# A change to a kernel

A Trainium2 kernel in raw Bass. Each change is traced through the code before it is run; then its result is given, and at the end why.

## The inputs

From the reference program:

~~~python
kernel_name = 'mk_seq_postln_d4_jaxref_r8_10c649'
~~~

The reference program's inputs, by name, type and shape:

~~~text
L0_attn_x: float32 [2, 512, 256]
L0_attn_wq: float32 [256, 256]
L0_attn_wk: float32 [256, 256]
L0_attn_wv: float32 [256, 256]
L0_attn_wu: float32 [256, 256]
L0_attn_wo: float32 [256, 256]
L0_ffn_Wg: float32 [8, 256, 256]
L0_ffn_Wu: float32 [8, 256, 256]
L0_ffn_Wd: float32 [8, 256, 256]
L0_ffn_Ga: float32 [2, 256, 64]
L0_ffn_Gb: float32 [2, 64, 256]
L0_ffn_Ua: float32 [2, 256, 64]
L0_ffn_Ub: float32 [2, 64, 256]
L0_ffn_Da: float32 [2, 256, 64]
L0_ffn_Db: float32 [2, 64, 256]
L0_ffn_Wr: float32 [256, 8]
L0_ffn_temperature: float32 [1]
L1_attn_w_q: float32 [256, 2048]
L1_attn_w_kv: float32 [256, 1024]
L1_attn_w_dense: float32 [2048, 256]
L1_ffn_wg: float32 [32, 256]
L1_ffn_w1: float32 [32, 256, 96]
L1_ffn_v1: float32 [32, 256, 96]
L1_ffn_w2: float32 [32, 96, 256]
L2_attn_W_kvD: float32 [64, 256]
L2_attn_W_qD: float32 [64, 256]
L2_attn_W_kU: float32 [128, 64]
L2_attn_W_vU: float32 [256, 64]
L2_attn_W_qU: float32 [128, 64]
L2_attn_W_rk: float32 [128, 256]
L2_attn_W_rq: float32 [128, 64]
L2_attn_W_o: float32 [256, 256]
L2_ffn_w_up_q: int32 [1024, 256]
L2_ffn_w_up_scale: float32 [1024, 4]
L2_ffn_b_up: float32 [1024]
L2_ffn_w_up_lora_a: float32 [256, 16]
L2_ffn_w_up_lora_b: float32 [16, 1024]
L2_ffn_w_down_q: int32 [256, 1024]
L2_ffn_w_down_scale: float32 [256, 16]
L2_ffn_b_down: float32 [256]
L2_ffn_w_down_lora_a: float32 [1024, 16]
L2_ffn_w_down_lora_b: float32 [16, 256]
L3_attn_Wq: float32 [256, 2048]
L3_attn_Wk: float32 [256, 2048]
L3_attn_Wv: float32 [256, 2048]
L3_attn_Wo: float32 [2048, 256]
L3_attn_lambda_q1: float32 [64]
L3_attn_lambda_k1: float32 [64]
L3_attn_lambda_q2: float32 [64]
L3_attn_lambda_k2: float32 [64]
L3_attn_gn_weight: float32 [2048]
L3_attn_gn_bias: float32 [2048]
L3_ffn_w1: float32 [704, 256]
L3_ffn_w2: float32 [704, 256]
L3_ffn_w3: float32 [256, 704]
~~~

## The kernel

This version passes the check below. Parts that the changes do not touch are left out, as marked.

~~~python
import math
from contextlib import ExitStack
import concourse.bass as bass
from concourse import mybir
P = 128
F32 = mybir.dt.float32
BF16 = mybir.dt.bfloat16
I32 = mybir.dt.int32
F32R = mybir.dt.float32r
ALU = mybir.AluOpType
ACT = mybir.ActivationFunctionType
AX = mybir.AxisListType
D = 256
NT = 8
T = NT * P
DC = D // P
BATCH = 2
SEQ = T // BATCH
HALF = 512
QT = SEQ // P
# ... lines 21 to 26 left out
    def __init__(self, sem, base=0):
        self.sem, self.base, self.n = sem, base, 0
# ... lines 29 to 37 left out
class Stage:
    def __init__(self, nc, name):
        self.nc, self.name, self.stack = nc, name, ExitStack()
    def __enter__(self):
        self.stack.__enter__()
# ... lines 43 to 54 stand in the diff
        return self.nc.alloc_semaphore(f"{self.name}_{name}")
# ... lines 56 to 69 left out
            turn(n - 2 + slot, slot, False, True)
# ... lines 71 to 80 stand in the diff
        self.nc, self.env, self.out, self.whole, self.projected = nc, env, out, whole, projected
        self.parts, self.carried = parts, carried
        self.added = None if carried else st.sem("added")
        self.bank = env.bank[first_bank:first_bank + 4]
# ... lines 85 to 91 left out
        self.transposed, self.high_copied, self.whole_copied, self.feat_copied, self.stored = (
            st.sem(n) for n in ("transposed", "high_copied", "whole_copied", "feat_copied", "stored"))
# ... lines 94 to 99 stand in the diff
        by_vector = sum(t in self.VECTOR_TILES for t in range(tiles))
        if by_vector:
            eng.wait_ge(self.normed, by_vector)
        eng.wait_ge(self.normed_act, tiles - by_vector)
    def vector(self, dve):
        nc, env, x_tok = self.nc, self.env, self.env.x_tok
# ... lines 106 to 148 left out
        nc, env, x_tok = self.nc, self.env, self.env.x_tok
# ... lines 150 to 179 left out
    def tensor(self, pe, waiting=True):
        if self.out is None:
            for half in range(2):
                if half and waiting:
                    keep_busy(self.nc, self.env, self.bank[3], 6)
                self.wait_normed(pe, 4 * half + 4)
                for c in range(DC):
                    for i in range(4):
# ... lines 188 to 194 stand in the diff
            for q in range(NT // 2):
                self.wait_normed(sp, 2 * q + 2)
# ... lines 197 to 203 stand in the diff
        h_hi, h_lo = (st.sb(f"h_{n}", [P, SLOTS, T], F32R) for n in ("hi", "lo"))
        if not exact_w:
            w_hi, w_lo = (st.sb(f"w_{n}", [P, SLOTS, D], F32R) for n in ("hi", "lo"))
        h_high, w_high, h_split, w_split, used = (st.sem(n) for n in ("h_high", "w_high", "h_split", "w_split", "used"))
        projected = st.sem("projected")
# ... lines 209 to 215 stand in the diff
        @block.tensor
        def _(pe):
            def product(k, t):
                tok, slot, stop = slice(t * P, (t + 1) * P), k % SLOTS, t % 2 == 1 and k == nk - 1
                if exact_w:
                    nc.tensor.matmul(close.acc(t), h_hi[:, slot, tok], w[:, k], start=False, stop=False)
# ... lines 222 to 228 stand in the diff
            for k in range(nk - TAIL):
                if not exact_w:
# ... lines 231 to 255 left out
        def _(dve):
            for k in range(nk):
                wait_slot(dve, k)
                for half in range(2):
                    dve.wait_ge(h_high, 2 * k + half + 1)
                    nc.vector.tensor_tensor(h_lo[:, k % SLOTS, half_cols(half)], hidden[:, k, half_cols(half)],
                                            h_hi[:, k % SLOTS, half_cols(half)].bitcast(F32), ALU.subtract).then_inc(h_split, 1)
# ... lines 263 to 268 stand in the diff
                    nc.scalar.activation(w_hi[:, k % SLOTS], w[:, k, :], ACT.Copy).then_inc(w_high, 1)
                for half in range(2):
                    nc.scalar.activation(h_hi[:, k % SLOTS, half_cols(half)], hidden[:, k, half_cols(half)], ACT.Copy).then_inc(h_high, 1)
# ... lines 272 to 285 stand in the diff
    def place(self, top):
# ... lines 287 to 293 stand in the diff
class GoldenPrefetch(Prefetch):
    E, F, R, NL = 8, 256, 64, 2
    SHAPES = {"w_router": ([P, DC, E], F32), "temperature": ([P, 1], F32), "before": ([P, E, E], F32),
              "w_nat": ([P, 2, 2, DC, F], F32), "lora_at": ([P, 3, NL, D], F32), "lora_b": ([P, 3, NL, D], F32)}
    SEMS = ("small_loaded", "lora_loaded", "w_loaded0", "w_loaded1")
# ... lines 299 to 306 left out
        sp.dma_start(t["before"][:], src["const_before"]).then_inc(self.sem["small_loaded"], 16)
# ... lines 308 to 311 left out
class GroupedPrefetch(Prefetch):
    HPG, HD, GROUPS = 4, 128, 4
# ... lines 314 to 316 left out
    SEMS = ("w_loaded", "zeroed", "w_rounded", "w_split")
    def load(self, sp, g=0):
# ... lines 319 to 347 left out
class TopPrefetch(Prefetch):
    EG, F = 4, 96
    SHAPES = {"w_router": ([P, DC, 32], F32), "w_nat": ([P, 2, 2, DC, 4 * 96], F32)}
    SEMS = ("small_loaded", "w_loaded0", "w_loaded1")
# ... lines 352 to 363 left out
    SEMS = ("w_loaded", "table_loaded")
# ... lines 365 to 369 left out
class LatentContext(Prefetch):
    H, R, BLOCK = 1024, 16, 64
    HC = H // P
    SHAPES = {"ctx": ([P, DC, T], F32), "wo_t": ([P, DC, D], F32), "up_at": ([R, D], F32), "up_b": ([R, H], F32),
              "down_at": ([R, H], F32), "down_b": ([R, D], F32), "b_up": ([P, HC], F32), "b_down": ([P, D], F32)}
    SEMS = ("wo_loaded", "up_loaded", "small_loaded", "up_centred", "up_scaled", "up_lora_made")
    def up_parts(self):
        return self.env.x_raw[:, 0], self.env.x_raw[:, 1]
    def load(self, sp):
        src, t = self.env.src, self.t
        W = lambda n: src[f"L2_ffn_{n}"]
# ... lines 381 to 387 left out
        sp.dma_start(t["wo_t"][:], src["L2_attn_W_o"].rearrange("(c p) d -> p c d", p=P)).then_inc(self.sem["wo_loaded"], 16)
# ... lines 389 to 409 left out
    SEMS = ("w_loaded0", "w_loaded1", "zeroed", "w_rounded", "w_split")
# ... lines 411 to 431 left out
class TernaryPrefetch(Prefetch):
    H = 704
    HC = -(-H // P)
# ... lines 435 to 439 left out
    SEMS = ("w_loaded0", "w_loaded1", "w_loaded2", "filled", "summed", "total_made", "thr_made", "compared", "quantised")
    def place(self, top):
        super().place(top)
        self.nc.sbuf_top = top
        for i in (1, 2, 3):
            self.t[f"w{i}_t"] = self.nc.alloc_sbuf_tensor(f"{self.name}_w{i}_t", self.SHAPES[f"w{i}"][0], F32R, side="right")
# ... lines 446 to 471 left out
        raw, parts, above, thr = (self.t[k] for k in (f"w{i + 1}", f"w{i + 1}_t", "above", "thr"))
        raw, parts = raw[:, c], parts[:, c]
# ... lines 474 to 483 left out
    def load(self, sp):
        H, HC, LAST = self.H, self.HC, self.LAST
# ... lines 486 to 490 left out
def linear_attention(nc, env, pre, nxt):
    bank, x_tok, ident, src = env.bank, env.x_tok, env.ident, env.src
    HEADS, HD = 16, 16
    with Stage(nc, "linatt") as st:
# ... lines 495 to 497 left out
        wo_hi, wo_lo = (st.sb(f"wo_{n}", [P, DC, D], F32R) for n in ("hi", "lo"))
# ... lines 499 to 510 left out
        with ExitStack() as inner:
# ... lines 512 to 531 left out
            gated = sem("gated")
# ... lines 533 to 535 left out
            inverted, u_scaled, projected = sem("head_inverted"), sem("u_scaled"), sem("projected")
            acc = lambda t: bank[4 + t // 2][:, t % 2 * D:(t % 2 + 1) * D]
            close = Closing(nc, env, "fin0", st, env.out if env.last == 1 else None, True, projected)
# ... lines 539 to 541 left out
# ... lines 542 to 548 stand in the diff
# ... lines 549 to 703 left out
            def _(dve):
# ... lines 705 to 753 left out
                for t in (5, 6, 7):
                    gate(t)
# ... lines 756 to 761 stand in the diff
    steps.do(dve, nc.vector.tensor_copy(parts[:, :, :, 1], rest))
    steps.do(dve, nc.vector.tensor_tensor(rest, rest, parts[:, :, :, 1], ALU.subtract))
    nc.vector.tensor_copy(parts[:, :, :, 2], rest).then_inc(made, 1)
class GatedExperts:
    LAG = 3
    def __init__(self, nc, env, st, name, ch, groups, load_inc, wb_slots, scaled_slots, w_nat=None, w_loaded=None, parts=True):
        self.nc, self.env, self.CH, self.K, self.groups, self.load_inc = nc, env, ch, 2 * ch, groups, load_inc
# ... lines 769 to 773 left out
        self.gate = st.sb("gate", [P, 2, HALF])
# ... lines 775 to 788 left out
        self.gate_read, self.mult, self.weighted = st.sem("gate_read"), st.sem("mult"), st.sem("weighted")
        self.h_high, self.h_split, self.d_high, self.d_split = (st.sem(n) for n in ("h_high", "h_split", "d_high", "d_split"))
        self.used, self.acc_made = st.sem("used"), st.sem("acc_made")
        self.close = Closing(nc, env, name, st, None, True, self.acc_made, parts=parts, carried=False)
# ... lines 793 to 880 left out
        for half in range(2):
# ... lines 882 to 901 left out
        for half in range(2):
# ... lines 903 to 922 left out
        nc, env = self.nc, self.env
# ... lines 924 to 972 left out
def golden_experts(nc, env, pre, nxt):
    bank, x_feat, ident, src = env.bank, env.x_feat, env.ident, env.src
    E, F, R, NL = 8, 256, 64, 2
    FC = F // P
# ... lines 977 to 979 left out
    with Stage(nc, "golden") as st:
        w_router, temperature, before, lora_at, lora_b = (pre.t[n] for n in ("w_router", "temperature", "before", "lora_at", "lora_b"))
        small_loaded, lora_loaded = pre.sem["small_loaded"], pre.sem["lora_loaded"]
        inv_temp = st.sb("inv_temp", [P, 1])
        ge = GatedExperts(nc, env, st, "golden", FC, E, 32, 2, 4, pre.t["w_nat"], [pre.sem["w_loaded0"], pre.sem["w_loaded1"]])
        ge.wb_slot = lambda q: q // FC % 2
# ... lines 986 to 1002 left out
        sem = lambda n: nc.alloc_semaphore(f"golden_{n}")
# ... lines 1004 to 1006 left out
# ... lines 1007 to 1018 stand in the diff
# ... lines 1019 to 1048 left out
        def _(pool):
# ... lines 1050 to 1054 left out
            ge.pool_program(pool, down_chunk, wb_wait)
            if nxt:
                nxt.split(pool)
        @block.tensor
# ... lines 1059 to 1068 stand in the diff
                    for n, part in enumerate((b_hi, b_lo)):
# ... lines 1070 to 1092 left out
                    pe.wait_ge(rows_read, 2)
# ... lines 1094 to 1099 stand in the diff
                                 scale=inv_temp[:]).then_inc(inhibited, 1)
            for q in range(2):
                ge.split_high(act, q, 0, q)
            act.wait_ge(vec, 3)
            nc.scalar.activation(near[:], dist[:], ACT.Exp, scale=-1 / 0.1).then_inc(measured, 1)
# ... lines 1105 to 1118 left out
            ge.scalar_program(act, down_chunk, after)
        @block.vector
# ... lines 1121 to 1126 stand in the diff
            steps.do(dve, nc.vector.tensor_scalar(wide[:], inh[:], CENTER, None, ALU.subtract))
# ... lines 1128 to 1177 left out
            for i in range(3):
                dve.wait_ge(at_high, i + 1)
# ... lines 1180 to 1185 stand in the diff
        for kt, at in chunks:
# ... lines 1187 to 1190 left out
def grouped_attention(nc, env, pre, nxt):
    bank, x_feat, src = env.bank, env.x_feat, env.src
    HEADS, GROUPS, HD = 16, 4, 128
    HPG = HEADS // GROUPS
    UNITS = HPG * BATCH
    JOBS = HPG * 2 + 2 + 2
    SCALE = HD ** -0.5
    with Stage(nc, "gqa") as st:
        w_dense = st.sb("w_dense", [P, HEADS, D])
        ctx = st.sb("ctx", [P, HEADS, T])
# ... lines 1201 to 1203 left out
        with Stage(nc, "gqa_att") as at:
# ... lines 1205 to 1216 left out
            sem = lambda n: nc.alloc_semaphore(f"gqa_{n}")
            dense_loaded = sem("dense_loaded")
            proj_made, proj_high, proj_low = sem("proj_made"), sem("proj_high"), sem("proj_low")
            scores_made, maxed, exped = sem("scores_made"), sem("maxed"), sem("exped")
# ... lines 1221 to 1233 stand in the diff
                    pre.load(sp, i + 1)
                sp.wait_ge(dense_loaded, 16)
# ... lines 1236 to 1378 left out
            def _(dve):
# ... lines 1380 to 1430 left out
                    lower_projection(0, j)
# ... lines 1432 to 1437 stand in the diff
def top8_experts(nc, env, pre, nxt):
    bank, x_feat, ident, src = env.bank, env.x_feat, env.ident, env.src
    E, F = 32, 96
    EG = 4
    GROUPS = E // EG
    CH = EG * F // P
    with Stage(nc, "top8") as work:
        if True:
# ... lines 1446 to 1452 left out
            ge = GatedExperts(nc, env, work, "top8", CH, GROUPS, 64, CH, 2 * CH, pre.t["w_nat"],
# ... lines 1454 to 1456 left out
            sem = lambda n: nc.alloc_semaphore(f"top8_{n}")
            down_loaded = sem("down_loaded")
            rows_stored = sem("rows_stored")
# ... lines 1460 to 1469 stand in the diff
                def spread(q):
# ... lines 1471 to 1488 left out
            def _(pool):
                def wb_wait(pool, k, i, q):
                    pool.wait_ge(ge.wb_loaded[q % CH], i * 64 + (q // CH + 1) * 32)
                ge.pool_program(pool, down_chunk, wb_wait)
            @block.tensor
# ... lines 1494 to 1503 stand in the diff
                        for half in range(2):
# ... lines 1505 to 1509 left out
# ... lines 1510 to 1515 stand in the diff
# ... lines 1516 to 1524 left out
                ge.scalar_program(act, down_chunk, after)
            @block.vector
            def _(dve):
# ... lines 1528 to 1533 stand in the diff
# ... lines 1534 to 1552 left out
                def between(k, half):
                    if (k, half) == (0, 1):
# ... lines 1555 to 1560 stand in the diff
    HALF_HD = HD // 2
    PAIR = 2
    PAIRS = HEADS // PAIR
    PUNITS = PAIR * BATCH
    UNITS = PAIRS * PUNITS
# ... lines 1566 to 1573 left out
    W = lambda n: src[f"L2_attn_W_{n}"]
    with Stage(nc, "mla") as st:
        ctx = nxt.t["ctx"]
        with Stage(nc, "mla_att") as at:
# ... lines 1578 to 1582 left out
            parts = at.sb("parts", [P, 2, 2, 2, T], F32R)
# ... lines 1584 to 1603 left out
# ... lines 1604 to 1610 stand in the diff
# ... lines 1611 to 1800 left out
            def _(dve):
# ... lines 1802 to 1859 left out
# ... lines 1860 to 1865 stand in the diff
    W = lambda n: src[f"L2_ffn_{n}"]
    ctx, wo_t, down_at, down_b, b_up, b_down = (pre.t[n] for n in ("ctx", "wo_t", "down_at", "down_b", "b_up", "b_down"))
    with Stage(nc, "q4") as st:
        down_t = st.sb("down_t", [P, HC, D])
        hidden = st.sb("hidden", [P, HC, T])
        with Stage(nc, "q4_up") as up:
            ctx_hi, ctx_lo = (up.sb(f"ctx_{n}", [P, DC, T], F32R) for n in ("hi", "lo"))
            wo_hi, wo_lo = (up.sb(f"wo_{n}", [P, DC, D], F32R) for n in ("hi", "lo"))
            up_w = up.sb("up_w", [P, DC, H])
            up_hi, up_lo = (up.sb(f"up_{n}", [P, DC, H], F32R) for n in ("hi", "lo"))
            down_q = up.sb("down_q", [P, HC, D])
# ... lines 1877 to 1882 stand in the diff
            down_centred, down_scaled, down_lora_made, down_made, biased = (sem(n) for n in ("down_centred", "down_scaled", "down_lora_made", "down_made", "biased"))
# ... lines 1884 to 1896 stand in the diff
                    rows = W("w_down_scale").rearrange("(c j) d -> j c d", j=per)[j]
                    sp.dma_start(down_scale[j * BLOCK:(j + 1) * BLOCK], rows.partition_broadcast(BLOCK)).then_inc(down_loaded, 16)
                if nxt:
                    nxt.load(sp)
                close.sync(sp)
# ... lines 1902 to 1907 stand in the diff
# ... lines 1908 to 1915 left out
                pool.wait_ge(close.transposed, 4)
                nc.gpsimd.tensor_tensor(x_tok[:], x_tok[:], b_down[:].unsqueeze(1).to_broadcast([P, NT, D]), ALU.add).then_inc(biased, 1)
                if nxt:
# ... lines 1919 to 1935 stand in the diff
                    last = nc.tensor.matmul(bank[hc // 2][:, hc % 2 * D:(hc % 2 + 1) * D], down_at[:, hc * P:(hc + 1) * P], down_b[:],
                                            start=True, stop=True)
                    if hc % 2:
                        last.then_inc(down_lora_made, 1)
                close.tensor(pe, waiting=False)
                for j, (hc, half) in enumerate(jobs):
# ... lines 1942 to 1947 left out
                    if j == 2:
                        pe.wait_ge(close.low_made, 4)
# ... lines 1950 to 1953 left out
# ... lines 1954 to 1963 stand in the diff
                close.scalar(act)
                for j, (hc, half) in enumerate(jobs):
                    act.wait_ge(hidden_made, j + 1)
                    nc.scalar.activation(hidden[:, hc, half * HALF:(half + 1) * HALF], bank[4 + j % 4], ACT.Relu,
# ... lines 1968 to 1976 stand in the diff
                    dve.wait_ge(pre.sem["up_lora_made"], j + 1)
                    nc.vector.tensor_tensor(up_w[up_part(j)], bank[j], up_deq[up_part(j)], ALU.add).then_inc(up_made, 1)
                close.vector(dve)
                for j in range(4):
# ... lines 1981 to 1987 stand in the diff
    HEADS, DH = 16, 64
    HD = 2 * DH
    LAMBDA_INIT = 0.8
    SCALE = 1.0 / math.sqrt(DH)
    PAIRS = HEADS // 2
    TURN = 4
    with Stage(nc, "diff") as st:
# ... lines 1995 to 2001 left out
        gn_loaded = st.sem("gn_loaded")
# ... lines 2003 to 2038 left out
        with Stage(nc, "diff_att") as at:
# ... lines 2040 to 2050 left out
            mixed = at.sb("mixed", [P, 2, QT, SEQ])
# ... lines 2052 to 2062 left out
            scores_made, maxed, exped = sem("scores_made"), sem("maxed"), sem("exped")
# ... lines 2064 to 2076 stand in the diff
                sp.dma_start(wo[:], src["L3_attn_Wo"].rearrange("(h p) n -> p h n", p=P)).then_inc(gn_loaded, 16)
                with sp.Fori(0, PAIRS - 1) as i:
                    for slot in range(2):
                        sp.wait_ge(q_made, i * TURN + (slot + 3))
# ... lines 2081 to 2288 left out
            def _(dve):
# ... lines 2290 to 2374 left out
                with dve.Fori(1, PAIRS - 1) as i:
                    turn(i, False, False)
# ... lines 2377 to 2382 stand in the diff
            w_hi, w_lo = (no.sb(f"w_{n}", [P, HEADS, D], F32R) for n in ("hi", "lo"))
            h_hi, h_lo = (no.sb(f"h_{n}", [P, 2, T], F32R) for n in ("hi", "lo"))
            w_scaled = no.sb("w_scaled", [P, 2, D])
            w_multiplied = no.sem("w_multiplied")
# ... lines 2387 to 2389 left out
            gn_read, cleared, shift_summed = no.sem("gn_read"), no.sem("cleared"), no.sem("shift_summed")
            TOTAL_AT = 4
            QUANTISED = (9, 11, 13, 15)
            shift_high, shift_low = no.sem("shift_high"), no.sem("shift_low")
            feat_made, h_high, h_low, used = no.sem("feat_made"), no.sem("h_high"), no.sem("h_low"), no.sem("used")
# ... lines 2395 to 2401 stand in the diff
                    if h:
# ... lines 2403 to 2408 stand in the diff
                shift(0)
# ... lines 2410 to 2428 left out
                        shift(h + 1)
# ... lines 2430 to 2435 stand in the diff
                    pool.wait_ge(cleared, 2)
# ... lines 2437 to 2440 left out
                for h in range(HEADS):
# ... lines 2442 to 2445 left out
                    if nxt and h in QUANTISED:
                        n = QUANTISED.index(h)
# ... lines 2448 to 2454 stand in the diff
                        n = 2 * h + half
# ... lines 2456 to 2461 left out
                        last.then_inc(feat_made, 1)
# ... lines 2463 to 2469 stand in the diff
                    if h + 1 < HEADS:
# ... lines 2471 to 2487 left out
                        last.then_inc(acc_made, 1)
# ... lines 2489 to 2494 stand in the diff
                def weights(h):
                    nc.scalar.activation(w_hi[:, h], wo[:, h], ACT.Copy, scale=gn[:, 0, h:h + 1]).then_inc(w_high, 1)
# ... lines 2497 to 2514 left out
                        nxt.sum_up(act, h - 1)
# ... lines 2516 to 2525 stand in the diff
    rows = lambda c: P if c < HC - 1 else LAST
    with Stage(nc, "tern") as st:
        w_in_t, w3_t = (pre.t["w1_t"], pre.t["w2_t"]), pre.t["w3_t"]
        gate = st.sb("gate", [P, 2, HALF])
# ... lines 2530 to 2544 stand in the diff
                    r = rows(hc)
# ... lines 2546 to 2568 stand in the diff
                    r = rows(hc)
# ... lines 2570 to 2577 stand in the diff
    env.golden = (1.0 / math.e, 0.5 - math.log(4.0 / 3.0), 0.5)
    env.src, env.out, env.last = src, out.rearrange("b s d -> (b s) d"), last
    with ExitStack() as keep:
        sb = lambda n, shape, dt=F32: keep.enter_context(nc.sbuf_tensor(n, shape, dt))
        env.x_tok = sb("x_tok", [P, NT, D])
        env.x_feat = sb("x_feat", [P, DC, T])
        start = nc.sbuf_base
        env.x_hi = sb("x_hi", [P, DC, T], F32R)
        env.x_lo = sb("x_lo", [P, DC, T], F32R)
        behind, nc.sbuf_base = nc.sbuf_base, start
        env.x_raw = nc.alloc_sbuf_tensor("x_raw", [P, 2, DC, T], F32)
        assert nc.sbuf_base == behind
        env.ident = sb("ident", [P, P])
        env.head_mask = sb("head_mask", [P, P])
        env.identb = sb("identb", [P, P], BF16)
        env.causal = sb("causal", [P, P], BF16)
        env.eps = sb("eps", [P, 1])
        env.blank = sb("blank", [P, HALF], BF16)
        env.psum = keep.enter_context(nc.psum_tensor("psum", [P, 8, 512], F32))
        env.bank = [env.psum[:, i, :] for i in range(8)]
        top = nc.sbuf_top
        sizes = [p.size() if p else 0 for p in PREFETCH] + [0]
        ahead = [p(nc, env, f"ahead{i}") if p else None for i, p in enumerate(PREFETCH)] + [None]
        for i, layer in enumerate(LAYERS[:last]):
            nxt = ahead[i + 1] if i + 1 < last else None
            if nxt:
                if i + 1 == len(LAYERS) - 1 or (i + 1) % 2 == 0:
                    nxt.place(top)
                else:
# ... lines 2607 to 2618 stand in the diff
# ... lines 2619 to 2632 left out
def layouts(inputs):
# ... lines 2634 to 2647 left out
    W = {n: t(f"L2_attn_W_{n}") for n in ("kvD", "qD", "kU", "vU", "qU", "rk", "rq")}
# ... lines 2649 to 2675 left out
~~~

## The check

Each version is built for the chip and then run in the instruction-level simulator with its race detector on. The run must end, and the outputs must be finite and agree with the reference within bounds. A version can fail by a data race, a semaphore race, a deadlock, NaN or inf, wrong values, a read of memory that it has not written, or a refusal by the build. The simulator fills memory that was never written with NaN and refuses most reads of bytes that still belong to an earlier tile.

## Change 1, to the kernel above

~~~diff
--- before.py
+++ after.py
@@ -43,12 +43,6 @@
         return self
     def __exit__(self, *a):
         return self.stack.__exit__(*a)
-    def block(self):
-        self.blocks = ExitStack()
-        self.stack.push(self.blocks)
-        return self.blocks.enter_context(self.nc.Block(no_gpsimd_drain=True))
-    def close_block(self):
-        self.blocks.close()
     def sb(self, name, shape, dt=F32):
         return self.stack.enter_context(self.nc.sbuf_tensor(f"{self.name}_{name}", shape, dt))
     def sem(self, name):
@@ -71,10 +65,13 @@
 def keep_busy(nc, env, bank, n):
     for _ in range(n):
         nc.tensor.matmul(bank, env.identb[:], env.blank[:], start=True, stop=True)
-def clear_rows(nc, env):
-    for b in range(4):
+def clear_rows(nc, env, rows=range(4)):
+    for b in rows:
         last = nc.tensor.matmul(env.bank[4 + b], env.identb[:], env.blank[:], start=True, stop=False)
     return last
+def settled(env, eng):
+    for signal, count in env.behind:
+        eng.wait_ge(signal, count)
 class Closing:
     VECTOR_TILES = (6, 7)
     def __init__(self, nc, env, name, st, out, whole, projected, first_bank=0, parts=True, carried=False):
@@ -94,6 +91,17 @@
         self.low_made = st.sem("low_made")
     def acc(self, t):
         return self.env.bank[4 + t // 2][:, t % 2 * D:(t % 2 + 1) * D]
+    def finished(self):
+        self.env.closed = self
+        if self.out is not None:
+            self.env.behind = ()
+        else:
+            self.env.behind = ((self.low_made, 4),) if self.parts else ((self.feat_copied, 2), (self.whole_copied, 2))
+    def wait_features(self, eng, half):
+        eng.wait_ge(self.feat_copied, half + 1)
+        eng.wait_ge(self.whole_copied, half + 1)
+    def wait_parts(self, eng, half):
+        eng.wait_ge(self.low_made, 2 * half + 2)
     def row(self, t):
         return self.acc(t) if self.carried else self.env.x_tok[:, t, :]
     def wait_normed(self, eng, tiles):
@@ -188,7 +196,7 @@
                         last = self.nc.tensor.transpose(self.bank[2 * half + c][:, i * P:(i + 1) * P],
                                                         self.env.x_tok[:, 4 * half + i, c * P:(c + 1) * P], self.env.ident[:])
                     last.then_inc(self.transposed, 1)
-            if waiting:
+            if waiting and not self.env.followed:
                 keep_busy(self.nc, self.env, self.env.bank[7], 8)
     def sync(self, sp):
         if self.out is not None:
@@ -197,7 +205,7 @@
                 sp.dma_start(self.out[2 * q * P:(2 * q + 2) * P, :].rearrange("(t p) d -> p t d", p=P),
                              self.env.x_tok[:, 2 * q:2 * q + 2, :]).then_inc(self.stored, 16)
             sp.wait_ge(self.stored, 16 * (NT // 2))
-def finish_layer(nc, env, name, nk, hidden, w, out=None, exact_w=False, whole=True, nxt=None, w_made=None):
+def finish_layer(nc, env, name, nk, hidden, w, out=None, exact_w=False, whole=True, nxt=None, w_made=None, early=False):
     bank = env.bank
     SLOTS = min(nk, 4)
     with Stage(nc, name) as st:
@@ -209,7 +217,7 @@
         close = Closing(nc, env, name, st, out, whole, projected)
         TAIL = min(nk, 3)
         half_cols = lambda half: slice(half * HALF, (half + 1) * HALF)
-        block = st.stack.enter_context(nc.Block(no_gpsimd_drain=True))
+        block = env.block
         def wait_slot(eng, k):
             if k >= SLOTS:
                 eng.wait_ge(used, k - SLOTS + 1)
@@ -222,7 +230,9 @@
                     return nc.tensor.matmul(close.acc(t), h_lo[:, slot, tok], w[:, k], start=False, stop=stop)
                 return product3(nc, close.acc(t), (h_hi[:, slot, tok], h_lo[:, slot, tok]), (w_hi[:, slot], w_lo[:, slot]),
                                 start=False, stop=stop)
-            keep_busy(nc, env, bank[0], 5)
+            if not early:
+                keep_busy(nc, env, bank[0], 5)
+            settled(env, pe)
             clear_rows(nc, env)
             if w_made:
                 pe.wait_ge(*w_made)
@@ -263,6 +273,7 @@
             close.vector(dve)
         @block.scalar
         def _(act):
+            settled(env, act)
             for k in range(nk):
                 wait_slot(act, k)
                 if not exact_w:
@@ -272,14 +283,17 @@
             close.scalar(act)
         @block.sync
         def _(sp):
+            settled(env, sp)
             if nxt:
                 nxt.load(sp)
             close.sync(sp)
+        close.finished()
 class Prefetch:
     SHAPES = {}
     SEMS = ()
     def __init__(self, nc, env, name):
         self.nc, self.env, self.name = nc, env, name
+        self.sem = {n: nc.alloc_semaphore(f"{self.name}_{n}") for n in self.SEMS}
     @classmethod
     def size(cls):
         return sum(-(-4 * math.prod(shape[1:]) // 32) * 32 for shape, _ in cls.SHAPES.values())
@@ -287,7 +301,6 @@
         nc = self.nc
         nc.sbuf_top = top
         self.t = {n: nc.alloc_sbuf_tensor(f"{self.name}_{n}", shape, dt, side="right") for n, (shape, dt) in self.SHAPES.items()}
-        self.sem = {n: nc.alloc_semaphore(f"{self.name}_{n}") for n in self.SEMS}
         self.low = nc.sbuf_top
     def load(self, sp):
         pass
@@ -542,7 +555,7 @@
             rnorm_of = lambda t: rnorm[:, t * HEADS:(t + 1) * HEADS].unsqueeze(2).to_broadcast([P, HEADS, HD])
             half_norm = lambda half: slice(half * QT * HEADS, (half + 1) * QT * HEADS)
             half_cols = lambda half: slice(half * HALF, (half + 1) * HALF)
-            block = inner.enter_context(nc.Block(no_gpsimd_drain=True))
+            block = env.block
             @block.sync
             def _(sp):
                 feat = src["L0_attn_x_feat"].rearrange("(c p) t -> p c t", p=P)
@@ -756,6 +769,7 @@
                 lower(1)
                 dve.wait_ge(x_loaded, 16)
                 close.vector(dve)
+            close.finished()
 def split_in_three(steps, dve, nc, parts, value, rest, made):
     steps.do(dve, nc.vector.tensor_copy(parts[:, :, :, 0], value))
     steps.do(dve, nc.vector.tensor_tensor(rest, value, parts[:, :, :, 0], ALU.subtract))
@@ -1007,12 +1021,13 @@
         at_high, at_low, lora_made, merged = (sem(n) for n in ("at_high", "at_low", "lora_made", "merged"))
         b_high, b_low = sem("b_high"), sem("b_low")
         vec = sem("vec")
-        block = st.block()
+        block = env.block
         LORA_BANK = (5, 6, 7, 5, 6, 5)
         LOW_FIRST = (E - NL) * FC
         down_chunk = lambda k: down_w[:, ds(k + NL * FC)] if not isinstance(k, int) or k < LOW_FIRST else down_w[:, ds(k - LOW_FIRST)]
         @block.sync
         def _(sp):
+            settled(env, sp)
             sp.dma_start(down_w[:], wd.rearrange("e (c p) d -> p (e c) d", p=P)).then_inc(down_loaded, 16)
             for e in range(NL):
                 for part, w in enumerate((wg, wu)):
@@ -1059,10 +1074,13 @@
         def _(pe):
             pe.wait_ge(small_loaded, 48)
             for t in range(NT):
+                if env.closed and t % 4 == 0:
+                    env.closed.wait_features(pe, t // 4)
                 for c in range(DC):
                     last = nc.tensor.matmul(bank[4][:, t * E:(t + 1) * E], x_feat[:, c, t * P:(t + 1) * P],
                                             w_router[:, c, :], start=c == 0, stop=c == 1)
             last.then_inc(logits_made, 1)
+            settled(env, pe)
             def low_rank(job):
                 i, e = job // NL, job % NL
                 for c in range(DC):
@@ -1094,6 +1112,7 @@
             ge.tensor_program(pe, after)
         @block.scalar
         def _(act):
+            settled(env, act)
             act.wait_ge(vec, 1)
             act.wait_ge(logits_made, 1)
             nc.scalar.activation(inh[:].rearrange("p t e -> p (t e)"), bank[4][:, 0:NT * E], ACT.Sigmoid,
@@ -1121,6 +1140,7 @@
         def _(dve):
             steps = Steps(vec)
             bc = lambda a, n: a.unsqueeze(2).to_broadcast([P, NT, n])
+            settled(env, dve)
             dve.wait_ge(small_loaded, 48)
             steps.add(nc.vector.reciprocal(inv_temp[:], temperature[:]))
             dve.wait_ge(inhibited, 1)
@@ -1180,6 +1200,7 @@
                 low = at_parts[R:P, i]
                 nc.vector.tensor_tensor(low, lora_at[R:P, i], low.bitcast(F32), ALU.subtract).then_inc(at_low, 1)
             ge.vector_program(dve, between)
+        ge.close.finished()
 CAUSAL_BANKS = [(4, [(0, 0)]), (5, [(1, 0)]), (7, [(2, 0), (3, 2 * P)])]
 def causal_transposes(nc, env, probs, made):
     for b, chunks in CAUSAL_BANKS:
@@ -1221,13 +1242,14 @@
             inverted, probs_ready = sem("inverted"), sem("probs_ready")
             t_made, t_high_act, t_high_dve, t_low = sem("t_made"), sem("t_high_act"), sem("t_high_dve"), sem("t_low")
             ctx_made, ctx_read = sem("ctx_made"), sem("ctx_read")
-            block = at.stack.enter_context(nc.Block(no_gpsimd_drain=True))
+            block = env.block
             jobs = [("k", 0, 0), ("q", 0, 0), ("k", 0, 1), ("v", 0, 0), ("q", 0, 1), ("v", 0, 1)]
             jobs += [("q", h, half) for h in range(1, HPG) for half in range(2)]
             EARLY = 3
             job_bank = lambda j: bank[j] if j < EARLY else bank[(4, 5, 7)[j % 3]]
             @block.sync
             def _(sp):
+                settled(env, sp)
                 sp.dma_start(w_dense[:], src["L1_attn_w_dense"].rearrange("(h p) n -> p h n", p=P)).then_inc(dense_loaded, 16)
                 with sp.Fori(0, GROUPS - 1) as i:
                     sp.wait_ge(proj_made, i * JOBS + JOBS)
@@ -1432,6 +1454,7 @@
                 with dve.Fori(0, GROUPS - 1) as g:
                     group(g, False)
                 group(GROUPS - 1, True)
+            env.behind = ((ctx_read, GROUPS * UNITS), (dense_loaded, 16))
         if nxt:
             nc.sbuf_top = nxt.low
         finish_layer(nc, env, "fin2", HEADS, ctx, w_dense, out=env.out if env.last == 3 else None, nxt=nxt)
@@ -1460,10 +1483,11 @@
             logits_made = sem("logits_made")
             exped, weighed, rows_made, rows_read = sem("exped"), sem("weighed"), sem("rows_made"), sem("rows_read")
             vec = sem("vec")
-            block = work.block()
+            block = env.block
             down_chunk = lambda k: down_w[:, ds(k)]
             @block.sync
             def _(sp):
+                settled(env, sp)
                 sp.dma_start(down_w[:], src["L1_ffn_w2"].rearrange("e f d -> (e f) d").rearrange("(k p) d -> p k d", p=P)).then_inc(down_loaded, 16)
                 if nxt:
                     nxt.load(sp)
@@ -1494,10 +1518,13 @@
             def _(pe):
                 pe.wait_ge(small_loaded, 16)
                 for t in range(NT):
+                    if env.closed and t % 4 == 0:
+                        env.closed.wait_features(pe, t // 4)
                     for c in range(DC):
                         last = nc.tensor.matmul(bank[6][:, t * E:(t + 1) * E], x_feat[:, c, t * P:(t + 1) * P],
                                                 w_router[:, c, :], start=c == 0, stop=c == 1)
                 last.then_inc(logits_made, 1)
+                settled(env, pe)
                 def after(k):
                     if k == 1:
                         pe.wait_ge(weighed, 1)
@@ -1510,6 +1537,7 @@
                 ge.tensor_program(pe, after)
             @block.scalar
             def _(act):
+                settled(env, act)
                 for q in range(2):
                     ge.split_high(act, q, 0, q)
                 act.wait_ge(vec, 2)
@@ -1528,6 +1556,7 @@
                 steps = Steps(vec)
                 bc = lambda a: a.unsqueeze(2).to_broadcast([P, NT, E])
                 logits = bank[6][:, 0:NT * E].rearrange("p (t e) -> p t e", e=E)
+                settled(env, dve)
                 for q in range(2):
                     ge.split_low(dve, q, 0, q)
                 dve.wait_ge(logits_made, 1)
@@ -1555,6 +1584,7 @@
                         chosen()
                 normalised()
                 ge.vector_program(dve, between)
+            ge.close.finished()
 def latent_attention(nc, env, pre, nxt):
     bank, x_feat, ident, src = env.bank, env.x_feat, env.ident, env.src
     HEADS, HD, L = 16, 16, 64
@@ -1604,7 +1634,7 @@
             scores_made, maxed, exped = at.sem("scores_made"), at.sem("maxed"), at.sem("exped")
             t_made, t_read_act, t_read_dve = at.sem("t_made"), at.sem("t_read_act"), at.sem("t_read_dve")
             ctx_made, ctx_read, inverted = at.sem("ctx_made"), at.sem("ctx_read"), at.sem("inverted")
-            block = at.stack.enter_context(nc.Block(no_gpsimd_drain=True))
+            block = env.block
             place = lambda n: (n // PUNITS, n % PUNITS % 2, n % PUNITS // 2) if n >= PUNITS else (0, n // 2, n % 2)
             probs_slot = lambda b, j: 2 * j + b
             score = (bank[0][:, 0:P], bank[1][:, 0:2 * P], bank[0][:, P:SEQ], bank[2])
@@ -1860,6 +1890,9 @@
                 for k in range(UNITS - 2 * LAG, UNITS):
                     read_context(k)
                 context(PAIRS - 1, 1)
+            env.behind = ((ctx_read, BATCH * PAIRS),)
+            env.scored = (scores_made, UNITS * QT)
+            env.mixed = (ctx_read, BATCH * 4)
 def four_bit_ffn(nc, env, pre, nxt):
     bank, x_tok, src = env.bank, env.x_tok, env.src
     H, BLOCK, HC = pre.H, pre.BLOCK, pre.HC
@@ -1877,6 +1910,8 @@
             down_scale = up.sb("down_scale", [P, HC, D])
             sem = up.sem
             down_loaded = sem("down_loaded")
+            low_first = sem("low_first")
+            FREE_FIRST = (0, 1, 2, 3, 6, 7, 4, 5)
             ctx_high, wo_high, ctx_split, wo_split, projected = (
                 sem(n) for n in ("ctx_high", "wo_high", "ctx_split", "wo_split", "projected"))
             up_made, up_high, up_split = (sem(n) for n in ("up_made", "up_high", "up_split"))
@@ -1884,13 +1919,14 @@
             hidden_made, hidden_read = sem("hidden_made"), sem("hidden_read")
             close = Closing(nc, env, "fin4", up, None, False, projected, first_bank=4)
             acc = close.acc
-            block = up.block()
+            block = env.block
             up_part = lambda j: (slice(None), j // 2, slice(j % 2 * HALF, (j % 2 + 1) * HALF))
             down_part = lambda j: (slice(None), slice(2 * j, 2 * j + 2))
             flat = lambda a: a.rearrange("p c d -> p (c d)")
             jobs = [(hc, half) for hh in range(2) for half in range(2) for hc in range(4 * hh, 4 * hh + 4)]
             @block.sync
             def _(sp):
+                settled(env, sp)
                 sp.dma_start(down_q[:], W("w_down_q").rearrange("(c p) d -> p c d", p=P)).then_inc(down_loaded, 16)
                 per = P // BLOCK
                 for j in range(per):
@@ -1902,6 +1938,9 @@
             @block.gpsimd
             def _(pool):
                 for c in range(DC):
+                    if c == 1:
+                        pool.wait_ge(ctx_high, 1)
+                        nc.gpsimd.tensor_tensor(ctx_lo[:, 0], ctx[:, 0], ctx_hi[:, 0].bitcast(F32), ALU.subtract).then_inc(low_first, 1)
                     pool.wait_ge(wo_high, c + 1)
                     nc.gpsimd.tensor_tensor(wo_lo[:, c], wo_t[:, c], wo_hi[:, c].bitcast(F32), ALU.subtract).then_inc(wo_split, 1)
                 for j in range(4):
@@ -1919,17 +1958,23 @@
                     nxt.split(pool)
             @block.tensor
             def _(pe):
-                clear_rows(nc, env)
                 for c in range(DC):
-                    pe.wait_ge(ctx_split, c + 1)
+                    tiles = FREE_FIRST if c == 0 else range(NT)
+                    if c == 0:
+                        clear_rows(nc, env, (0, 1, 3))
+                        pe.wait_ge(low_first, 1)
+                    else:
+                        pe.wait_ge(ctx_split, 1)
                     pe.wait_ge(wo_split, c + 1)
-                for t in range(NT):
-                    tok = slice(t * P, (t + 1) * P)
-                    for c in range(DC):
+                    for t in tiles:
+                        tok = slice(t * P, (t + 1) * P)
+                        if c == 0 and t == FREE_FIRST[6]:
+                            settled(env, pe)
+                            clear_rows(nc, env, (2,))
                         last = product3(nc, acc(t), (ctx_hi[:, c, tok], ctx_lo[:, c, tok]), (wo_hi[:, c], wo_lo[:, c]), start=False,
                                         stop=t % 2 == 1 and c == DC - 1)
-                    if t % 2:
-                        last.then_inc(projected, 1)
+                        if c and t % 2:
+                            last.then_inc(projected, 1)
                 for hc in range(HC):
                     if hc % 2 == 0:
                         pe.wait_ge(up_made, hc // 2 + 1)
@@ -1954,10 +1999,14 @@
                     last.then_inc(hidden_made, 1)
             @block.scalar
             def _(act):
+                act.wait_ge(*env.scored)
+                act.wait_ge(*env.mixed)
                 act.wait_ge(pre.sem["wo_loaded"], 16)
-                for c in range(DC):
-                    nc.scalar.activation(ctx_hi[:, c], ctx[:, c], ACT.Copy).then_inc(ctx_high, 1)
-                    nc.scalar.activation(wo_hi[:, c], wo_t[:, c], ACT.Copy).then_inc(wo_high, 1)
+                nc.scalar.activation(wo_hi[:, 0], wo_t[:, 0], ACT.Copy).then_inc(wo_high, 1)
+                nc.scalar.activation(ctx_hi[:, 0], ctx[:, 0], ACT.Copy).then_inc(ctx_high, 1)
+                nc.scalar.activation(wo_hi[:, 1], wo_t[:, 1], ACT.Copy).then_inc(wo_high, 1)
+                settled(env, act)
+                nc.scalar.activation(ctx_hi[:, 1], ctx[:, 1], ACT.Copy).then_inc(ctx_high, 1)
                 for j in range(4):
                     act.wait_ge(up_made, j + 1)
                     nc.scalar.activation(up_hi[up_part(j)], up_w[up_part(j)], ACT.Copy).then_inc(up_high, 1)
@@ -1968,9 +2017,9 @@
                                          bias=b_up[:, hc:hc + 1]).then_inc(hidden_read, 1)
             @block.vector
             def _(dve):
-                for c in range(DC):
-                    dve.wait_ge(ctx_high, c + 1)
-                    nc.vector.tensor_tensor(ctx_lo[:, c], ctx[:, c], ctx_hi[:, c].bitcast(F32), ALU.subtract).then_inc(ctx_split, 1)
+                settled(env, dve)
+                dve.wait_ge(ctx_high, 2)
+                nc.vector.tensor_tensor(ctx_lo[:, 1], ctx[:, 1], ctx_hi[:, 1].bitcast(F32), ALU.subtract).then_inc(ctx_split, 1)
                 up_deq = pre.up_parts()[0]
                 dve.wait_ge(pre.sem["up_scaled"], 4)
                 for j in range(4):
@@ -1981,7 +2030,7 @@
                     dve.wait_ge(down_lora_made, j + 1)
                     dve.wait_ge(down_scaled, j + 1)
                     nc.vector.tensor_tensor(flat(down_t[down_part(j)]), bank[j], flat(down_q[down_part(j)]), ALU.add).then_inc(down_made, 1)
-            up.close_block()
+            env.behind = ((hidden_read, len(jobs)), (down_made, 4), (biased, 1))
         finish_layer(nc, env, "fin5", HC, hidden, down_t, out=env.out if env.last == 6 else None, whole=False)
 def differential_attention(nc, env, pre, nxt):
     bank, psum, x_feat, ident, src = env.bank, env.psum, env.x_feat, env.ident, env.src
@@ -2064,13 +2113,14 @@
             inverted, ratioed, mixed_made = sem("inverted"), sem("ratioed"), sem("mixed_made")
             t_made, t_read = sem("t_made"), sem("t_read")
             ctx_made, ctx_read, stats_made = sem("ctx_made"), sem("ctx_read"), sem("stats_made")
-            block = at.stack.enter_context(nc.Block(no_gpsimd_drain=True))
+            block = env.block
             rows = [slice(0, DH), slice(DH, P)]
             k_bank = lambda unit: bank[4 + 2 * unit] if isinstance(unit, int) and unit < 2 else bank[7]
             q_bank = lambda unit: bank[5 + 2 * unit] if isinstance(unit, int) and unit < 2 else bank[7]
             v_bank = lambda job: bank[4 + job] if isinstance(job, int) and job < 2 else bank[7]
             @block.sync
             def _(sp):
+                settled(env, sp)
                 for i, n in enumerate(("q1", "k1", "q2", "k2")):
                     sp.dma_start(lam_in[i], src[f"L3_attn_lambda_{n}"].partition_broadcast(P)).then_inc(lam_loaded, 16)
                 sp.dma_start(gn_raw[:], src["L3_attn_gn"]).then_inc(gn_loaded, 16)
@@ -2377,6 +2427,8 @@
                 turn(PAIRS - 1, False, True)
                 read_context(PAIRS * TURN - 1, TURN - 1, HEADS - 1)
                 context_stats(PAIRS * TURN - 1, TURN - 1, HEADS - 1)
+            env.behind = ((stats_made, PAIRS * TURN), (gn_loaded, 32))
+            turned = (t_read, PAIRS * TURN * QT)
         if nxt:
             nc.sbuf_top = nxt.low
         with Stage(nc, "diff_norm") as no:
@@ -2395,7 +2447,7 @@
             w_high, w_split, acc_made = no.sem("w_high"), no.sem("w_split"), no.sem("acc_made")
             close = Closing(nc, env, "fin6", no, env.out if env.last == 7 else None, False, acc_made)
             acc = close.acc
-            block = no.block()
+            block = env.block
             @block.vector
             def _(dve):
                 def shift(h):
@@ -2403,6 +2455,7 @@
                         dve.wait_ge(shift_summed, h)
                     nc.vector.scalar_tensor_tensor(shift_row[:, h % 2], wo[:, h], gn[:, 1, h:h + 1], shift_row[:, 1 - h % 2], ALU.mult,
                                                    ALU.add).then_inc(shift_summed, 1)
+                settled(env, dve)
                 normalise_by_vector(1)
                 dve.wait_ge(cleared, 2)
                 dve.wait_ge(gn_read, 1)
@@ -2430,6 +2483,7 @@
                 close.vector(dve)
             @block.gpsimd
             def _(pool):
+                settled(env, pool)
                 nc.gpsimd.memset(ones[:].bitcast(F32), 1.0).then_inc(cleared, 1)
                 nc.gpsimd.memset(shift_row[:, 1], 0.0).then_inc(cleared, 1)
                 if nxt:
@@ -2448,7 +2502,6 @@
                         nxt.quantise(pool, n // DC, n % DC, n)
             @block.tensor
             def _(pe):
-                clear_rows(nc, env)
                 def transposes(h):
                     pe.wait_ge(normed, h + 1)
                     for half in range(2):
@@ -2463,7 +2516,10 @@
                 def product(h, t):
                     tok = slice(t * P, (t + 1) * P)
                     return product3(nc, acc(t), (h_hi[:, h % 2, tok], h_lo[:, h % 2, tok]), (w_hi[:, h], w_lo[:, h]), start=False, stop=False)
+                pe.wait_ge(*turned)
                 transposes(0)
+                settled(env, pe)
+                clear_rows(nc, env)
                 for h in range(HEADS):
                     if nxt and h == TOTAL_AT + 1:
                         pe.wait_ge(nxt.sem["thr_made"], 2)
@@ -2489,6 +2545,8 @@
                 close.tensor(pe)
             @block.scalar
             def _(act):
+                act.wait_ge(*turned)
+                act.wait_ge(gn_loaded, 32)
                 nc.scalar.activation(gn[:], gn_raw[:], ACT.Copy,
                                      scale=1.0 - LAMBDA_INIT).then_inc(gn_read, 1)
                 act.wait_ge(gn_read, 1)
@@ -2516,10 +2574,11 @@
                 close.scalar(act)
             @block.sync
             def _(sp):
+                settled(env, sp)
                 if nxt:
                     nxt.load(sp)
                 close.sync(sp)
-            no.close_block()
+            close.finished()
 def ternary_ffn(nc, env, pre, nxt):
     bank = env.bank
     H, HC, LAST = pre.H, pre.HC, pre.LAST
@@ -2530,15 +2589,16 @@
         hidden = st.sb("hidden", [P, HC, T])
         table = st.sb("table", [P, 1])
         with ExitStack() as inner:
-            sem = lambda n: inner.enter_context(nc.semaphore(f"tern_{n}"))
+            sem = lambda n: nc.alloc_semaphore(f"tern_{n}")
             x1_made, x2_made, gated, multiplied = sem("x1_made"), sem("x2_made"), sem("gated"), sem("multiplied")
-            block = inner.enter_context(nc.Block(no_gpsimd_drain=True))
+            block = env.block
             @block.gpsimd
             def _(pool):
                 for c in range(HC):
                     pre.quantise(pool, 2, c, 2 * DC + c)
             @block.vector
             def _(dve):
+                settled(env, dve)
                 nc.vector.memset(hidden[LAST:P, HC - 1, :], 0.0)
                 for j in range(2 * HC):
                     hc, half, s = j // 2, j % 2, j % 2
@@ -2546,23 +2606,26 @@
                     dve.wait_ge(gated, j + 1)
                     dve.wait_ge(x2_made, j + 1)
                     nc.vector.tensor_tensor(hidden[0:r, hc, half * HALF:(half + 1) * HALF], gate[0:r, s, :],
-                                            bank[4 + 2 * s + 1][0:r, :], ALU.mult).then_inc(multiplied, 1)
+                                            bank[2 * s + 1][0:r, :], ALU.mult).then_inc(multiplied, 1)
             @block.tensor
             def _(pe):
                 pe.wait_ge(pre.sem["quantised"], 2 * DC)
                 for j in range(2 * HC):
                     hc, half, s = j // 2, j % 2, j % 2
                     r = rows(hc)
+                    if j < 2:
+                        env.closed.wait_parts(pe, half)
                     if j >= 2:
                         pe.wait_ge(multiplied, j - 1)
                     for i, made in ((0, x1_made), (1, x2_made)):
                         for c in range(DC):
                             for n, part in enumerate((env.x_hi, env.x_lo)):
-                                last = nc.tensor.matmul(bank[4 + 2 * s + i][0:r, :], w_in_t[i][:, c, hc * P:hc * P + r],
+                                last = nc.tensor.matmul(bank[2 * s + i][0:r, :], w_in_t[i][:, c, hc * P:hc * P + r],
                                                         part[:, c, half * HALF:(half + 1) * HALF], start=c + n == 0, stop=c + n == 2)
                         last.then_inc(made, 1)
             @block.scalar
             def _(act):
+                settled(env, act)
                 nc.scalar.activation(table[:], env.eps[:], ACT.Sigmoid)
                 for j in range(2 * HC):
                     hc, s = j // 2, j % 2
@@ -2570,8 +2633,9 @@
                     act.wait_ge(x1_made, j + 1)
                     if j >= 2:
                         act.wait_ge(multiplied, j - 1)
-                    nc.scalar.activation(gate[0:r, s, :], bank[4 + 2 * s][0:r, :], ACT.Sigmoid, scale=-1.0).then_inc(gated, 1)
-        finish_layer(nc, env, "fin7", HC, hidden, w3_t, out=env.out if env.last == 8 else None, exact_w=True,
+                    nc.scalar.activation(gate[0:r, s, :], bank[2 * s][0:r, :], ACT.Sigmoid, scale=-1.0).then_inc(gated, 1)
+            env.behind = ((multiplied, 2 * HC),)
+        finish_layer(nc, env, "fin7", HC, hidden, w3_t, out=env.out if env.last == 8 else None, exact_w=True, early=True,
                      w_made=(pre.sem["quantised"], 2 * DC + HC))
 def program(nc, src, out, last=8):
     env = Env()
@@ -2607,12 +2671,20 @@
                     nxt.place(top - max(sizes[i], sizes[i + 2]))
             alive = [p.low for p in (ahead[i], nxt) if p and (p is not nxt or i + 1 not in LATE)]
             nc.sbuf_top = min(alive + [top])
-            with nc.cleanup_on_exit():
-                layer(nc, env, ahead[i], nxt)
+            env.followed = i + 1 < last and i + 1 not in OPENS
+            if i in OPENS:
+                group = keep.enter_context(ExitStack())
+                group.enter_context(nc.cleanup_on_exit())
+                env.block = group.enter_context(nc.Block(no_gpsimd_drain=True))
+                env.behind, env.closed = (), None
+            layer(nc, env, ahead[i], nxt)
+            if not env.followed:
+                group.close()
 LAYERS = [linear_attention, golden_experts, grouped_attention, top8_experts, latent_attention, four_bit_ffn, differential_attention,
           ternary_ffn]
 PREFETCH = [None, GoldenPrefetch, GroupedPrefetch, TopPrefetch, LatentPrefetch, LatentContext, DifferentialPrefetch, TernaryPrefetch]
 LATE = {3, 7}
+OPENS = {0, 2, 4, 6}
 LAST = 8
 def constants():
     import numpy as np
~~~

### Trace

1. Hunks in order.
- `Stage.block` and `close_block` go. `clear_rows` takes `rows`. `settled` waits on `env.behind`.
- `Closing` gains `finished`, `wait_features` and `wait_parts`. The trailing `keep_busy` on bank 7 runs only when not `env.followed`.
- `finish_layer` uses `env.block`, gains `early`, and has `settled` on PE, ACT and SP.
- `Prefetch` semaphores move from `place` to `__init__`.
- linatt, golden, gqa, top8, mla, q4, diff and tern use `env.block`. Each sets `env.behind` or calls `finished`.
- q4: `low_first`, `FREE_FIRST`, split clears and product order, ACT order, DVE chunk 1 only.
- diff_norm: `turned` and later clears. tern: banks 0-3 for 4-7, `wait_parts`, `alloc_semaphore`.
- `program`: one block per pair of layers, by `OPENS`.

2. What disappears with the blocks? Layers 0+1, 2+3, 4+5 and 6+7 now share a block, and inner stages such as q4_up and fin5 share it too. The end-of-block join between them is gone. In this kernel most SBUF or PSUM reuse across a boundary now needs a semaphore wait. `settled` supplies one only from the point where it is called on a queue.

3. linatt to golden. `finished` gives `(low_made, 4)` for fin0, since `parts` is true. SP, ACT and DVE call `settled` first. PE writes router logits to bank 4 after `wait_features(pe, 0)`. Bank 4 holds acc(0) and acc(1). PE already ran `close.tensor`, which waited for 4 and then 8 normed tiles, so those readers are finished. Chunks t=4..7 wait for count 2. The order holds.

4. gqa to fin2 to top8. `env.behind` is `ctx_read` at GROUPS*UNITS = 32 and `dense_loaded` at 16. The fin2 PE first issues `keep_busy(nc, env, bank[0], 5)`, ahead of `settled`. Is bank 0 free? The last context product consumes probabilities read out of the score banks, so its operands should imply those reads; the exact gqa bank use is left out. top8 then writes bank 6, acc(4) and acc(5), after only the first feature count. `wait_normed(pe, 8)` preceded it on PE, so bank 6's readers are done.

5. mla to q4, PSUM. PE clears rows 0, 1, 3, which are banks 4, 5, 7, before any wait. `CAUSAL_BANKS` names exactly 4, 5, 7 for transposes; their copies feed context products that PE has already issued. Bank 6 is cleared after `settled`, where `ctx_read` must reach BATCH*PAIRS = 16. `FREE_FIRST[6]` is tile 4, so products for tiles 4 and 5 follow that clear.

6. q4 counts. ACT emits wo_high 1, ctx_high 1, wo_high 2, then after `settled` ctx_high 2. Pool takes wo_high 1, then at c=1 ctx_high 1, raises low_first to 1, then takes wo_high 2. PE takes low_first 1 and wo_split 1 for c=0; for c=1 it takes ctx_split 1 and wo_split 2. DVE waits ctx_high 2 and raises ctx_split once. No cycle appears. At c=1 the tiles run 0..7, so `projected` rises after 1, 3, 5, 7, in the same meaning as before. Each group starts from a cleared bank and ends on its odd tile at c=1.

7. Is ctx chunk 0 complete when ACT reads it? `env.mixed` is `ctx_read` at 8. Heads 0..7 of width 16 are pairs 0..3, at two batches each, giving 8. That closes the data side. Overlap of ctx_hi with mla storage depends on allocations left out.

8. q4_up to fin5, banks 0-3. PE writes `bank[hc // 2]` for the down LoRA and raises `down_lora_made`. After `close.vector(dve)` DVE runs j=0..3: it waits `down_lora_made`, then `down_scaled`, then reads `bank[j]` and raises `down_made`. PE meanwhile runs `close.tensor(pe, waiting=False)` and 16 jobs, with outputs in banks 4..7 as ACT's `bank[4 + j % 4]` shows.

9. Which wait brings PE behind the DVE read of bank 0? At j=2 it waits `close.low_made` 4. That belongs to the closing, and the DVE down loop comes after `close.vector`. ACT's `hidden_read` depends on `hidden_made` and on ACT's own closing, not on `down_made`. Pool's `biased` waits `close.transposed`. None covers the down read.

10. Next on PE, fin5 is called without `early`, so `if not early: keep_busy(nc, env, bank[0], 5)` comes first. Only afterwards does `settled(env, pe)` wait for `(down_made, 4)`. Five matmuls of 128 partitions by 512 columns overwrite the whole of bank 0, and no printed wait puts them after DVE's j=0 read. Before the change `up.close_block()` separated them. The Trainium skill's PSUM page says a TensorE write and a VectorE read in one bank and quadrant at once raise a collision, and here the bytes are the same too. Some q4 PE job lines are left out; the printed dependences of a hidden job give them no need for `down_made`.

11. Could timing hide it? DVE's read may come early in the 16 jobs, but `down_scaled` comes from Pool and nothing bounds it. A race detector judges ordering, so likely timing does not close this.

12. diff to diff_norm. PE and ACT start after `turned`, t_read at PAIRS*TURN*QT = 8*4*4 = 128, before `stats_made` is complete. PE's accumulator clears follow `settled`. Which storage head 0's normalisation touches is left out, so this stays open.

13. tern. j=0 writes banks 0, 1 after low_made 2; j=1 writes banks 2, 3 after low_made 4. These match the closing's banks 2*half+c. fin7 has `early=True`, so PE does not touch bank 0 while gate reads it. Accumulator clears on banks 4..7 follow `multiplied` at 2*HC = 12. The bank numbers agree in PE, ACT and DVE.

14. Semaphores. tern's move to `alloc_semaphore` keeps them alive past the inner stack. Prefetch semaphores were already made outside the per-layer cleanup, so their earlier allocation adds no reset.

15. Weighing. Counts and bank moves mostly close. The unclosed place is fin5's warm-up matmuls into bank 0 against the q4 `down_made` read, with the wait one line too late. The diff_norm early start is a lesser possibility of the same kind. The forecast is a data race reported on PSUM bank 0 between TensorE and VectorE.

Verdict before the run: it fails with a data race (chance of passing: 32 in 100).

### Result

The version failed with a data race.

~~~text
PsumBankConflict: PSUM bank conflict (core 0): PE WRITE(psum) and the earlier DVE READ(psum) both use PSUM bank 0, partitions 0-31, and nothing orders them: the earlier instruction is DVE instruction #1066 and engine PE is only synchronized with DVE instructions through #1065.
Prior Instruction I-10480 : DVE TensorTensor wait:S[q4_up_down_scaled]>=1 out=[dt.float32@q4_down_t_set:[[2048, 128], [1, 512]]] in=[dt.float32@psum_set:[[4096, 128], [1, 512]], dt.float32@q4_up_down_q_set:[[2048, 128], [1, 512]]] op=AluOpType.add  update:S[q4_up_down_made]++1
Current Instruction I-10492 :  PE Matmult out=[dt.float32@psum_set:[[4096, 128], [1, 512]]] in=[dt.bfloat16@blank_set:[[512, 128], [1, 512]], dt.bfloat16@identb_set:[[128, 128], [1, 128]]] start_tensor_calc=True stop_tensor_calc=True tile_size=(128, 128) tile_position=(0, 0) 
~~~

## Trying a fix

Step 10 found this fault. I-10480 is the q4 DVE add for j=0, instruction #1066; I-10492 is a `keep_busy` matmul, with PE synchronized only through #1065. The repair must put `settled(env, pe)` before that warm-up, which also orders the same line in fin2.

~~~diff
--- before.py
+++ after.py
@@ -231,7 +231,7 @@
                 return product3(nc, close.acc(t), (h_hi[:, slot, tok], h_lo[:, slot, tok]), (w_hi[:, slot], w_lo[:, slot]),
                                 start=False, stop=stop)
+            settled(env, pe)
             if not early:
                 keep_busy(nc, env, bank[0], 5)
-            settled(env, pe)
             clear_rows(nc, env)
             if w_made:
~~~

PE now waits for `down_made` 4 before it touches bank 0, so all four DVE reads of banks 0-3 are behind it. The same waits already stood ahead of `clear_rows`, so no new cycle or count arises, and `early` keeps fin7 as it was. The remaining risk is a second race that this one hid, most likely where diff_norm starts on `turned` alone, since its storage and bank lines are partly left out. Chance of passing: 77 in 100.

The patched version passed the check.

The run confirms the cure for fin5 and shows no second race; the patched version was not run on a chip. "The repair must put `settled(env, pe)` before that warm-up" is too strong: a wait for `down_made` at 1 would do, since the warm-up writes only bank 0, which the DVE add for j=0 reads. The patch therefore adds more order than needed. The warm-ups of fin5 and fin2 can no longer overlap the rest of `env.behind`: `hidden_read` and `biased`, or `ctx_read` and `dense_loaded`. The fin2 part is not proven needed.

## Why change 1 failed

The rule comes from the message: two engines that use one PSUM bank in the same partitions need an order between them. The kernel before the change had it from `up.close_block()`, which ended the q4_up block before fin5 opened its own.

On a chip the failing version risks harm: the Trainium skill's PSUM page says a TensorE write meeting a VectorE read in one bank and quadrant raises `PSUM_COLLISION` and spoils the read. A late read would also find the warm-up product instead of the LoRA term. Not run on a chip.

The trace in hindsight. The forecast was right. Steps 8 to 10 decided it, and they hold. Recounted: 16 jobs, `ctx_read` 16 and 8, `t_read` 128, `multiplied` 12. Step 11's "`down_scaled` comes from Pool" rested on left-out lines, and so did step 5's statement that the mla transposes use banks 4, 5 and 7 and that their copies feed products already issued: no printed line of mla uses `CAUSAL_BANKS`. The message settles step 10's doubt about the unprinted PE job lines: none orders PE behind the read. Steps 4, 7 and 12 stayed partly open on left-out lines. For step 4 the patched version puts fin2's warm-up behind `settled`, so its pass does not show whether the early warm-up was safe there. The lines of steps 7 and 12 are kept as they were, and the simulator accepted them; no chip run settles them.

To carry over. When a block boundary is replaced by explicit waits, find on each queue the first instruction after the old boundary that touches each reused bank or buffer, warm-up matmuls into a scratch PSUM bank included, and check that a wait on that queue, direct or through other engines, orders it after the earlier uses that it conflicts with.
